# A change to a kernel

A Trainium2 kernel in raw Bass. Each change is traced through the code before it is run; then its result is given, and at the end why.

## The inputs

From the reference program:

~~~python
kernel_name = 'mk_gnn_resnorm_d4_gnn_r8_f1b6bf'
~~~

The reference program's inputs, by name, type and shape:

~~~text
x: float32 [6250, 128]
src: int32 [100000]
dst: int32 [100000]
edge_attr_128: float32 [100000, 128]
L0_gnn_w1: float32 [128, 128]
L0_gnn_b1: float32 [128]
L0_gnn_we: float32 [128, 128]
L0_gnn_be: float32 [128]
L0_gnn_eps: float32 []
L0_gnn_gn_weight: float32 [128]
L0_gnn_gn_bias: float32 [128]
L0_gnn_gn_mean_scale: float32 [128]
L1_gnn_W_w: float32 [128, 128]
L1_gnn_W_b: float32 [128]
L1_gnn_a_w: float32 [256, 1]
L1_gnn_a_b: float32 [1]
L2_gnn_Wq: float32 [128, 128]
L2_gnn_bq: float32 [128]
L2_gnn_Wk: float32 [128, 128]
L2_gnn_bk: float32 [128]
L2_gnn_Wv: float32 [128, 128]
L2_gnn_bv: float32 [128]
L3_gnn_re_w1: float32 [384, 256]
L3_gnn_re_b1: float32 [256]
L3_gnn_re_w2: float32 [256, 128]
L3_gnn_re_b2: float32 [128]
L3_gnn_oe_w1: float32 [128, 256]
L3_gnn_oe_b1: float32 [256]
L3_gnn_oe_w2: float32 [256, 128]
L3_gnn_oe_b2: float32 [128]
L3_gnn_ea_w1: float32 [256, 256]
L3_gnn_ea_b1: float32 [256]
L3_gnn_ea_w2: float32 [256, 128]
L3_gnn_ea_b2: float32 [128]
~~~

## The kernel

This version passes the check below. Parts that the changes do not touch are left out, as marked.

~~~python
from contextlib import ExitStack
import numpy as np
import concourse.bass as bass
from concourse import mybir
from concourse.alu_op_type import AluOpType as ALU
F32 = mybir.dt.float32
BF16 = mybir.dt.bfloat16
I32 = mybir.dt.int32
ACT = mybir.ActivationFunctionType
AX = mybir.AxisListType
P = 128
N, E, D = 6250, 100000, 128
HID = 256
HEADS, HD = 8, 16
NT = 50
NP = NT * P
RT = (N + P - 1) // P
ET = (E + P - 1) // P
EP = ET * P
PAD_NODE = RT * P - 1
G = 4
# ... lines 22 to 32 stand in the diff
    taken = []
# ... lines 34 to 43 left out
def pipeline(eng, iters, per, *stages, lags=None, loads=0):
    lags = lags or range(len(stages))
    last = max(lags)
    begin = loads + per * max(0, -(-(last - loads) // per))
    rounds = (iters * per - begin) // per
    def fixed(turns):
        for t in turns:
            for stage, lag in zip(stages, lags):
                if 0 <= t - lag < iters * per:
                    stage(*divmod(t - lag, per))
    fixed(range(begin))
    with eng.Fori(0, rounds) as m:
        for t in range(begin, begin + per):
# ... lines 57 to 62 stand in the diff
        skip_runtime_bounds_check_because="the step table is clamped to this range when it is made")
    return vals
def phase_tables(nc, k, table0, table, agg):
    with ExitStack() as c:
        sb = lambda n, s, d: c.enter_context(nc.sbuf_tensor(n, s, d))
        sem = semaphores(nc, c, "t_")
# ... lines 69 to 83 left out
        ek = sb("t_ek", [P, 2, SB], I32)
# ... lines 85 to 92 left out
        hi_idx = sb("t_hi_idx", [P, ST], I32)
        loi = sb("t_loi", [P, SB, P], I32)
# ... lines 95 to 101 stand in the diff
        tabled, begun, table_stored = sem("tabled"), sem("begun"), sem("table_stored")
# ... lines 103 to 105 left out
        with nc.Block() as block:
            @block.sync
            def _(sp):
# ... lines 109 to 111 left out
                first = [(k.w["L0_gnn_w1t"][:], k.small["L0_gnn_w1t"]),
                         (k.X[:], k.small["x"].rearrange("(t p) d -> p t d", p=P)),
                         (k.b["L0_gnn_b1"][:], k.small["L0_gnn_b1"].to_broadcast([P, D])),
                         (k.b["L0_gnn_be"][:], k.small["L0_gnn_be"].to_broadcast([P, D])),
# ... lines 116 to 121 stand in the diff
                small += [(k.b[n][:], k.small[n].to_broadcast([P, k.small[n].shape[1]])) for n in ROWS_RESIDENT[2:]]
                small += [(k.kv_b[:, h * D:(h + 1) * D], k.small[n].to_broadcast([P, D]))
# ... lines 124 to 136 left out
                for n in range(2):
                    sp.dma_start(k.ek[n][0:1, :], k.ek_dram[n:n + 1, :]).then_inc(got, 16)
                for g, (at, n) in enumerate(quads):
                    sp.wait_ge(tabled, g + 1)
                    sp.dma_start(flat(table0, at, n), flat(table, at, n)).then_inc(table_stored, 16)
# ... lines 142 to 147 stand in the diff
            @block.gpsimd
            def _(g):
                g.iota(step_i[:], pattern=[[P, SB]], base=0, channel_multiplier=1).then_inc(const, 1)
                g.iota(k.lane_i[:], pattern=[[1, P]], base=0, channel_multiplier=0).then_inc(const, 1)
# ... lines 152 to 160 left out
            def _(v):
                n = [0]
                def link(ins):
                    n[0] += 1
                    ins.then_inc(chain, 1)
                    v.wait_ge(chain, n[0])
# ... lines 167 to 231 left out
                v.sem_inc(conv, 3)
                for j in range(SB):
                    v.wait_ge(turned, 2 * j + 2)
# ... lines 235 to 242 stand in the diff
                link(v.scalar_tensor_tensor(out=alive[:], in0=relf[:], scalar=float(P), in1=alive[:],
# ... lines 244 to 249 stand in the diff
            @block.scalar
            def _(a):
                a.wait_ge(spread, 1)
# ... lines 253 to 298 left out
def phase_linear(nc, k, name, X, W, cols, bias, OUT, tables=(), also=None, scale=1.0, parts=None, extra=(),
                 storing=None, after=None):
    with ExitStack() as c:
        sb = lambda n, s, d: c.enter_context(nc.sbuf_tensor(name + n, s, d))
        sem = semaphores(nc, c, name)
        tile = sb("_tile", [P, NG, 4, P], F32)
        tile_t = sb("_tile_t", [P, NG, 4, P], F32)
        staged, turned, copied, product, added, stored = (
            sem(n) for n in ("_staged", "_turned", "_copied", "_product", "_added", "_stored"))
# ... lines 308 to 320 left out
                def stage(i, j):
                    v.tensor_copy(tile[:, j, 0:SIZES[j], :], X[:, tiles(i, j), :]).then_inc(staged, 1)
# ... lines 323 to 403 left out
    def link(ins):
        n[0] += 1
        ins.then_inc(sem, 1)
        v.wait_ge(sem, n[0])
    return link
class Norm:
# ... lines 410 to 413 left out
        sb = lambda n, s: c.enter_context(nc.sbuf_tensor(name + n, s, F32))
        self.stats = sb("stats", [P, NT, 6])
        self.mean, self.half, self.root, self.shift = (sb(n, [P, NT]) for n in ("mean", "half", "root", "shift"))
        self.counted, self.ask, self.rooted, self.known, self.done, self.scaled = (
            sem(n) for n in ("counted", "ask", "rooted", "known", "done", "scaled"))
    def vector(self, link, v, Y, OUT):
        of_cut = lambda cut: (b[:, cut] for b in (self.mean, self.half, self.root, self.shift))
        for n, cut in enumerate(self.CUTS):
# ... lines 422 to 434 left out
        for n, cut in enumerate(self.CUTS):
# ... lines 436 to 443 left out
    def scalar(self, a, Y, OUT):
        for n, cut in enumerate(self.CUTS):
            a.wait_ge(self.ask, n + 1)
            self.nc.scalar.activation(self.half[:, cut], self.root[:, cut], ACT.Sqrt).then_inc(self.rooted, 1)
        for n, cut in enumerate(self.CUTS):
            a.wait_ge(self.known, n + 1)
            for t in range(cut.start + self.ON_VECTOR, cut.stop):
# ... lines 451 to 535 stand in the diff
                v.wait_ge(marked, 2)
                v.scalar_tensor_tensor(out=hi, in0=hi, scalar=1.0, in1=live, op0=ALU.add, op1=ALU.mult).then_inc(marked, 1)
                v.wait_ge(marked, 3)
# ... lines 539 to 574 stand in the diff
        sb = lambda n, s, d: c.enter_context(nc.sbuf_tensor("n0_" + n, s, d))
        sem = semaphores(nc, c, "n0_")
# ... lines 577 to 634 left out
                    pe.matmul(k.psum[:, n, 0:D], k.ones[:], total[:, n, :], start=True, stop=True).then_inc(have, 1)
# ... lines 636 to 642 stand in the diff
        @block.gpsimd
        def _(g):
            g.tensor_tensor(S2, Hs, a_w[1], ALU.mult).then_inc(multiplied, 1)
        @block.vector
# ... lines 647 to 660 stand in the diff
        at = [0]
# ... lines 662 to 667 left out
        count16 = c.enter_context(nc.sbuf_tensor("o_count16", [P, SB, NT], BF16))
# ... lines 669 to 672 left out
        node, nought = take([P, SB]), take([P, NT])
        table = take([P, SB], I32)
        chain, cast, summed, digits_known, stored, table_known, kept, got = (
            sem(n) for n in ("chain", "cast", "summed", "digits_known", "stored", "table_known", "kept", "got"))
        with nc.Block() as block:
# ... lines 678 to 713 left out
            def _(sp):
# ... lines 715 to 719 left out
                with nc.allow_non_contiguous_dma(reason="a column per block of steps"):
                    sp.dma_start(k.order_dram[0].rearrange("(j p) -> p j", p=P), table).then_inc(kept, 16)
                sp.wait_ge(kept, 16)
# ... lines 723 to 736 stand in the diff
        used += U * NT
        wide = room16[:, used:].bitcast(F32)
        away = wide[:, 0:U * P].rearrange("p (j e) -> p j e", j=PER)
        picked = wide[:, U * P:U * P + U * WIDE].rearrange("p (j q n) -> p j q n", j=PER, q=G8)
        placed = wide[:, U * (P + WIDE):U * (P + WIDE + NT)].rearrange("p (j q n) -> p j q n", j=PER, q=G8)
# ... lines 742 to 747 stand in the diff
        rel_used, lo_used, lo_ready, mask_ready, scored, placed_done, expanded, read, place_read, rows_ready, slot_free = (
            sem(n) for n in ("rel_used", "lo_used", "lo_ready", "mask_ready", "scored", "placed", "expanded", "read",
                             "place_read", "rows_ready", "slot_free"))
        chain, ready, preset, bias_in, sp_turn, pool_turn = (
            sem(n) for n in ("chain", "ready", "preset", "bias_in", "sp_turn", "pool_turn"))
# ... lines 753 to 756 left out
        with nc.Block() as block:
# ... lines 758 to 774 left out
            def _(pe):
# ... lines 776 to 780 left out
                        regs["node"] = load_steps(nc, pe, k.ek[1], i * U, RT - 1)
# ... lines 782 to 787 left out
                def score(i, j):
# ... lines 789 to 791 left out
# ... lines 792 to 800 stand in the diff
                def expand(i, j):
                    n = PER * i + j
# ... lines 803 to 813 stand in the diff
# ... lines 814 to 836 left out
            def _(v):
                link_no = [0]
                def link(ins):
                    link_no[0] += 1
                    ins.then_inc(preset, 1)
                    v.wait_ge(preset, link_no[0])
# ... lines 843 to 845 left out
# ... lines 846 to 853 stand in the diff
                    v.wait_ge(rel_in[j], 16 * i + 16)
                    v.wait_ge(rows_ready, 2 * (PER * i + j) + 2)
                    v.tensor_scalar(is_rel[:, j, :], rel[:, j, :], k.part[:, 0:1], None, ALU.is_equal).then_inc(rel_used, 1)
# ... lines 857 to 902 left out
            def _(g):
                with g.Fori(0, ITERS) as i:
                    for u in range(U):
# ... lines 906 to 908 left out
                        if u % G == 0:
# ... lines 910 to 917 stand in the diff
    with ExitStack() as c:
        sem = semaphores(nc, c, "x_")
# ... lines 920 to 948 left out
def phase_attend(nc, k, by_src, agg, room):
    SLOTS = 8
    TURNS = STEPS // (SLOTS * G)
    with ExitStack() as c:
        sem = semaphores(nc, c, "a_")
# ... lines 954 to 960 stand in the diff
# ... lines 961 to 1000 left out
                def one_hot(i, g):
                    v.wait_ge(group_in[g], 16 * i + 16)
                    v.wait_ge(product, SLOTS * i + g + 1)
                    v.tensor_tensor(oh[:, g], k.lane[:].unsqueeze(1).to_broadcast([P, G, P]),
                                    ring[:, g * G:(g + 1) * G, D + 1:D + 2].to_broadcast([P, G, P]),
                                    ALU.is_equal).then_inc(oh_ready, 1)
# ... lines 1007 to 1009 left out
                        regs["node"] = load_steps(nc, v, k.order, n * G, NT - 1)
# ... lines 1011 to 1020 left out
        sem = semaphores(nc, c, "b_")
# ... lines 1022 to 1032 left out
def phase_heads_edges(nc, k, table, Q3, agg, AW, room, before):
    with ExitStack() as c:
        sb = lambda n, s, d: c.enter_context(nc.sbuf_tensor("h_" + n, s, d))
        sem = semaphores(nc, c, "h_")
        idx = sb("idx", [P, U], I32)
        rows = room[:, 0:U * 2 * D].rearrange("p (u d) -> p u d", d=2 * D)
# ... lines 1039 to 1047 stand in the diff
        oht_ready, oh_ready, product, kq_ready, clipped, weighed, msg_ready, spread, added, zero, chain = (
            sem(n) for n in ("oht_ready", "oh_ready", "product", "kq_ready", "clipped", "weighed", "msg_ready", "spread",
# ... lines 1050 to 1052 left out
        with nc.Block() as block:
# ... lines 1054 to 1077 left out
                        regs["node"] = load_steps(nc, pe, k.ek[1], i * U, RT - 1)
# ... lines 1079 to 1105 left out
            def _(v):
# ... lines 1107 to 1111 left out
                v.sem_inc(msg_ready, GROUPS)
# ... lines 1113 to 1119 stand in the diff
                    v.wait_ge(rel_in[j], 16 * i + 16)
                    v.tensor_scalar(oht[:, j % 2, :], rel[:, j, :], k.part[:, 0:1], None, ALU.is_equal).then_inc(oht_ready, 1)
                def sum_matrix(i, j):
                    v.wait_ge(spread, GROUPS * i + j + 1)
# ... lines 1124 to 1151 left out
                            regs["node"] = load_steps(nc, v, k.ek[1], i * U, RT - 1)
# ... lines 1153 to 1163 left out
        sem = semaphores(nc, c, "g_")
# ... lines 1165 to 1182 left out
def phase_relation_edges(nc, k, table, D3, agg, before):
    with ExitStack() as c:
        sb = lambda n, s, d: c.enter_context(nc.sbuf_tensor("r_" + n, s, d))
        sem = semaphores(nc, c, "r_")
        room = k.X[:].rearrange("p t d -> p (t d)")
        rows = room[:, 0:U * HID].rearrange("p (u d) -> p u d", d=HID)
        msg = room[:, U * HID:U * HID + 2 * G * HID].rearrange("p (h q d) -> p h q d", h=2, d=HID)
# ... lines 1190 to 1196 stand in the diff
        row_in = k.row_in
        idx_ready, pool_turn, sp_turn = sem("idx_ready"), sem("pool_turn"), sem("sp_turn")
        oht_ready, oh_ready, product, summed, msg_ready, spread, added, zero = (
            sem(n) for n in ("oht_ready", "oh_ready", "product", "summed", "msg_ready", "spread", "added", "zero"))
# ... lines 1201 to 1203 left out
        with nc.Block() as block:
# ... lines 1205 to 1235 left out
                        regs["node"] = load_steps(nc, pe, k.ek[1], i * U, RT - 1)
# ... lines 1237 to 1264 left out
            def _(v):
# ... lines 1266 to 1268 left out
                v.sem_inc(summed, 2 * GROUPS)
# ... lines 1270 to 1276 stand in the diff
                    v.wait_ge(rel_in[j], 16 * i + 16)
                    v.tensor_scalar(oht[:, j % 2, :], rel[:, j, :], k.part[:, 0:1], None, ALU.is_equal).then_inc(oht_ready, 1)
# ... lines 1279 to 1297 left out
                def add_sums(q):
                    def add_one(i, j):
                        if j == 0 and q == 0:
                            regs["node"] = load_steps(nc, v, k.ek[1], i * U, RT - 1)
                        n = GROUPS * i + j
                        if q == 0:
                            v.wait_ge(spread, n + 3)
                        t = bass.ds(regs["node"][G * j + q], 1)
                        v.wait_ge(added, G * n + q + 2 * G)
                        v.tensor_tensor(agg[:, t, :], agg[:, t, :], sums(j, q).unsqueeze(1), ALU.add).then_inc(added, 1)
                    return add_one
# ... lines 1309 to 1312 left out
        sb = lambda n, s, d: c.enter_context(nc.sbuf_tensor("u_" + n, s, d))
        sem = semaphores(nc, c, "u_")
# ... lines 1315 to 1329 left out
        weighed, folded, fold_copied, deg_turned, row_made, staged, turned, copied, hidden, active, product, added = (
            sem(n) for n in ("weighed", "folded", "fold_copied", "deg_turned", "row_made", "staged", "turned", "copied",
                             "hidden", "active", "product", "added"))
# ... lines 1333 to 1400 left out
                def stage(i, j):
                    if not (isinstance(i, int) and i == 0):
                        v.wait_ge(x_in[1], 16)
                    v.tensor_copy(tile[j][:, 0, :].rearrange("p (t d) -> p t d", d=P), k.X[:, tiles(i, j), :])
                    for f in range(2):
                        ins = v.tensor_copy(tile[j][:, 1 + f, :].rearrange("p (t d) -> p t d", d=P),
                                            agg[:, tiles(i, j), f * P:(f + 1) * P])
                    ins.then_inc(staged, 1)
# ... lines 1409 to 1431 left out
        sem = semaphores(nc, c, "z_")
# ... lines 1433 to 1461 left out
def build(nc, ap, out):
    k = Kit()
    k.small = ap
    k.ea_t, k.src, k.dst = ap["ea_t"], ap["src"], ap["dst"]
    dram = lambda n, s, d: nc.dram_tensor(n, s, d, kind="Internal").ap()
# ... lines 1467 to 1471 left out
    k.lo_rows = dram("lo_rows", (ST, P), BF16)
    table0 = dram("table0", (NP, D), F32)
# ... lines 1474 to 1480 stand in the diff
        k.psum = c.enter_context(nc.psum_tensor("psum", [P, 8, 512], F32))
        k.lane_i, k.part_i = sb("lane_i", [P, P], I32), sb("part_i", [P, 1], I32)
        k.lane, k.part, k.minus_part = sb("lane", [P, P], F32), sb("part", [P, 1], F32), sb("minus_part", [P, 1], F32)
        k.ident, k.ones = sb("ident", [P, P], F32), sb("ones", [P, P], F32)
        k.earlier, k.ones16, k.worth = sb("earlier", [P, P], BF16), sb("ones16", [P, P], BF16), sb("worth", [P, P], BF16)
        k.worth_of, k.step_no = sb("worth_of", [P, 4], F32), sb("step_no", [P, SB], F32)
        k.hi_rows, k.count = sb("hi_rows", [P, SB, P], BF16), sb("count", [P, SB, ITERS], F32)
# ... lines 1488 to 1496 stand in the diff
        k.kv = sb("w_kv", [P, 2 * D], F32)
        k.b = {n: sb("b_" + n, [P, ap[n].shape[1]], F32) for n in ROWS_RESIDENT}
# ... lines 1499 to 1505 stand in the diff
        k.kv_stored, k.ps_stored = c.enter_context(nc.semaphore("kv_stored")), c.enter_context(nc.semaphore("ps_stored"))
        k.turn_free = c.enter_context(nc.semaphore("turn_free"))
        k.X = sb("X", [P, NT, D], F32)
        R1 = sb("R1", [P, NT, 256], F32)
        r1 = R1[:].rearrange("p t d -> p (t d)")
        half1 = lambda b: r1[:, b * NT * D:(b + 1) * NT * D].rearrange("p (t d) -> p t d", d=D)
        agg = half1(0)
        phase_tables(nc, k, tiled(table0), half1(1), agg)
# ... lines 1514 to 1532 stand in the diff
        stores = phase_linear(nc, k, "l2", k.X[:], k.kv[:], 2 * D, k.kv_b[:], R1[:], tables=[(None, None, tiled(table_kv))],
                              storing=k.kv_stored)
        phase_linear(nc, k, "l3", k.X[:], k.w["L2_gnn_Wq"][:], D, k.b["L2_gnn_bq"][:], upper,
# ... lines 1536 to 1563 stand in the diff
        arrays[name] = np.ascontiguousarray(inputs[name])
    for name in ROWS:
        arrays[name] = np.asarray(inputs[name]).reshape(1, -1)
# ... lines 1567 to 1570 left out
    arrays = layout(inputs)
# ... lines 1572 to 1578 left out
~~~

## The check

Each version is built for the chip and then run in the instruction-level simulator with its race detector on. The run must end, and the outputs must be finite and agree with the reference within bounds. A version can fail by a data race, a semaphore race, a deadlock, NaN or inf, wrong values, a read of memory that it has not written, or a refusal by the build. The simulator fills memory that was never written with NaN and refuses most reads of bytes that still belong to an earlier tile. The race detector takes semaphore waits and drains, with what follows from them, as order. Queue order serves between TensorE's matmuls and transposes, except in the row-tile case below; on another engine it does not order a compute instruction's write after an earlier compute instruction's read, whatever the distance. It also counts as data races, when nothing orders them, two engines on one PSUM bank and 32-partition quadrant, reads included; two matmuls from different row tiles of one tiling mode into one bank and quadrant; and two Pool instructions in which different Q7 cores both read or both write the same 16 partitions, the cores being counted from each operand's start partition. A wait on an engine's compute instruction covers its earlier compute instructions. Most reads of SBUF or PSUM bytes last written under another tensor's name are refused, padding included.

## Change 1, to the kernel above

~~~diff
--- before.py
+++ after.py
@@ -22,11 +22,14 @@
 GROUPS = 4
 U = G * GROUPS
 ITERS = 2 * -(-(ET + RT - 1) // (2 * U))
+RING = 64
+TILE_GROUPS = -(-ET // G)
+CYCLES = -(-ET // U)
+TILE_COLS = (CYCLES + 1) * U
 STEPS = ITERS * U
 SB = -(-(STEPS + U) // P)
 ST = SB * P
 ROW = D + 2
-FAR = float(2 ** 18)
 EPS = 1e-5
 NEG = -3.0e38
 def semaphores(nc, c, prefix):
@@ -57,6 +60,19 @@
             for stage, lag in zip(stages, lags):
                 stage(m + (t - lag) // per, (t - lag) % per)
     fixed(range(begin + rounds * per, iters * per + last))
+def staggered(eng, per, *stages, loads=0):
+    rounds = (min(lag + count for _, lag, count in stages) - loads) // per
+    def fixed(turns):
+        for t in turns:
+            for stage, lag, count in stages:
+                if 0 <= t - lag < count:
+                    stage(*divmod(t - lag, per))
+    fixed(range(loads))
+    with eng.Fori(0, rounds) as m:
+        for t in range(loads, loads + per):
+            for stage, lag, _ in stages:
+                stage(m + (t - lag) // per, (t - lag) % per)
+    fixed(range(loads + rounds * per, max(lag + count for _, lag, count in stages)))
 def load_steps(nc, eng, row, first, top, count=U):
     _, vals = nc.values_load_multi_w_load_instructions(
         row[0:1, bass.ds(first, count)], engines=[eng.engine], min_val=0, max_val=top,
@@ -95,7 +111,7 @@
         loaded, spread, rows, gathered = sem("loaded"), sem("spread"), sem("rows"), k.gathered
         weighted, edges_known, copied = sem("weighted"), sem("edges_known"), sem("copied")
         chain, stored, turned, const, got = sem("chain"), sem("stored"), sem("turned"), sem("const"), sem("got")
-        conv, tables = sem("conv"), sem("tables")
+        conv, tables, idx_in = sem("conv"), sem("tables"), sem("idx_in")
         tile_t = sb("t_tile_t", [P, 2, 4, P], F32)
         b1e = sb("t_b1e", [P, D], F32)
         x_in, x_turned, x_copied, x_product = sem("x_in"), sem("x_turned"), sem("x_copied"), sem("x_product")
@@ -116,6 +132,7 @@
                          (k.one_eps[:], k.small["L0_gnn_eps"].to_broadcast([P, 1]))]
                 for to, of in first:
                     sp.dma_start(to, of).then_inc(x_in, 16)
+                sp.dma_start(k.tile_idx, k.small["src_by_lane"]).then_inc(idx_in, 16)
                 small = [(k.w[n][:].rearrange("p (r d) -> p r d", d=k.small[n].shape[1]),
                           k.small[n].rearrange("(r p) d -> p r d", p=P)) for n in RESIDENT[1:]]
                 small += [(k.kv[:, 0:D], k.small["L2_gnn_Wk"]), (k.kv[:, D:2 * D], k.small["L2_gnn_Wv"])]
@@ -142,6 +159,7 @@
                 sp.wait_ge(conv, 3)
                 sp.dma_start(k.rel_rows.rearrange("(j p) e -> p j e", p=P), relh[:]).then_inc(stored, 16)
                 sp.dma_start(k.lo_rows.rearrange("(j p) e -> p j e", p=P), lof[:]).then_inc(stored, 16)
+                sp.wait_ge(idx_in, 16)
                 sp.wait_ge(stored, 64)
                 sp.wait_ge(got, 32)
                 sp.wait_ge(table_stored, 16 * len(quads))
@@ -235,8 +253,8 @@
                     link(v.tensor_copy(k.rel_cols[:, j * P:(j + 1) * P], k.psum[:, 2 * (j % 2), 0:P]))
                     link(v.tensor_copy(k.src_cols[:, j * P:(j + 1) * P], k.psum[:, 2 * (j % 2) + 1, 0:P]))
                     v.sem_inc(k.turn_free, 1)
-                link(v.tensor_copy(k.src_idx[:], k.src_cols))
-                link(v.tensor_scalar(hi_idx[:], k.src_idx[:], 7, None, ALU.arith_shift_right))
+                link(v.tensor_copy(hi_idx[:], k.src_cols[:]))
+                link(v.tensor_scalar(hi_idx[:], hi_idx[:], 7, None, ALU.arith_shift_right))
                 link(v.tensor_copy(k.hi_cols, hi_idx[:]))
                 link(v.tensor_scalar(srcg[:], srcg[:], 7, None, ALU.arith_shift_right))
                 link(v.tensor_scalar(alive[:], relf[:], 0.0, None, ALU.is_ge))
@@ -244,6 +262,8 @@
                                             op0=ALU.is_lt, op1=ALU.mult))
                 link(v.scalar_tensor_tensor(out=alive[:], in0=srcg[:], scalar=1.0, in1=alive[:], op0=ALU.add, op1=ALU.mult))
                 link(v.tensor_scalar(k.hi_rows[:], alive[:], -1.0, None, ALU.add))
+                v.wait_ge(got, 32)
+                link(v.tensor_scalar(k.slot[:], k.ek[0][:], RING - 1, None, ALU.bitwise_and))
                 v.wait_ge(weighted, 16 * (len(RESIDENT) + len(ROWS_RESIDENT) + 5))
                 link(v.tensor_scalar(k.b["L2_gnn_bq"][:], k.b["L2_gnn_bq"][:], HD ** -0.5, None, ALU.mult))
                 link(v.memset(k.none[:], 0.0))
@@ -451,85 +471,93 @@
                 ins = self.nc.scalar.activation(OUT[:, t, :], Y[:, t, :], ACT.Identity, bias=self.shift[:, t:t + 1],
                                                 scale=self.root[:, t:t + 1])
             ins.then_inc(self.scaled, 1)
-def phase_conv_edges(nc, k, table, agg, room, before, by_src):
+def phase_conv_edges(nc, k, table, agg, room, by_src):
     with ExitStack() as c:
         sb = lambda n, s, d: c.enter_context(nc.sbuf_tensor("c0_" + n, s, d))
         sem = semaphores(nc, c, "c0_")
-        idx = sb("idx", [P, U], I32)
-        ea = room[:, 0:U * P].rearrange("p (u e) -> p u e", e=P)
-        rows = room[:, U * P:U * (P + D)].rearrange("p (u d) -> p u d", d=D)
-        msg = sb("msg", [P, 2, G, D], F32)
+        idx = sb("idx", [P, 2, U], I32)
+        ring = room[:, 0:RING * D].rearrange("p (u d) -> p u d", d=D)
+        rows = room[:, RING * D:(RING + U) * D].rearrange("p (u d) -> p u d", d=D)
+        ea = room[:, (RING + U) * D:(RING + 2 * U) * D].rearrange("p (j e) -> p j e", e=G * P)
         oh = sb("oh", [P, 2, G, P], F32)
-        same_high = sb("same_high", [P, SB, P], BF16)
-        matched, counted, marked, fill_done = sem("matched"), sem("counted"), sem("marked"), sem("fill_done")
-        filled = by_src.rearrange("(t p) d -> p t d", p=P)
-        ea_in = [sem(f"ea_in{u}") for u in range(U)]
+        ea_in = [sem(f"ea_in{j}") for j in range(GROUPS)]
         row_in = k.row_in
         ea_free, row_free, idx_ready, pool_turn = sem("ea_free"), sem("row_free"), sem("idx_ready"), sem("pool_turn")
         product, summed, msg_ready, oh_ready, spread, added = (
             sem(n) for n in ("product", "summed", "msg_ready", "oh_ready", "spread", "added"))
+        same_high = sb("same_high", [P, SB, P], BF16)
+        matched, counted, marked, fill_done = sem("matched"), sem("counted"), sem("marked"), sem("fill_done")
+        filled = by_src[0:STEPS * P, :].rearrange("(t p) d -> p t d", p=P)
+        PER = RING // G
+        TURNS = PER // GROUPS
+        STEP_GROUPS = STEPS // G
+        of_ring = lambda j: ring[:, G * j:G * j + G, :]
         with nc.Block() as block:
             @block.sync
             def _(sp):
-                with sp.Fori(0, ITERS) as i:
-                    tile = load_steps(nc, sp, k.ek[0], i * U, ET - 1)
-                    for u in range(U):
-                        if u % G == 0:
-                            sp.wait_ge(ea_free, GROUPS * i + u // G + 1)
-                        sp.dma_start(ea[:, u, :], k.ea_t[:, bass.ds(tile[u] * P, P)]).then_inc(ea_in[u], 16)
+                def load(i, j):
+                    sp.wait_ge(ea_free, PER * i + j + 1)
+                    sp.dma_start(ea[:, j % GROUPS, :], k.ea_t[:, bass.ds((PER * i + j) * (G * P), G * P)]
+                                 ).then_inc(ea_in[j % GROUPS], 16)
+                staggered(sp, PER, (load, 0, TILE_GROUPS))
             @block.gpsimd
             def _(g):
-                with g.Fori(0, ITERS) as i:
-                    for u in range(U):
-                        if u % G == 0:
-                            g.wait_ge(idx_ready, GROUPS * i + u // G + 1)
-                            g.wait_ge(row_free, GROUPS * i + u // G + 1)
-                            g.sem_inc(pool_turn, 1)
+                def gather(i, j):
+                    if j % GROUPS == 0:
+                        g.wait_ge(idx_ready, TURNS * i + j // GROUPS + 1)
+                    g.wait_ge(row_free, PER * i + j + 1)
+                    g.sem_inc(pool_turn, 1)
+                    for q in range(G):
+                        u = G * (j % GROUPS) + q
                         g.indirect_dma_start(out=rows[:, u, :], out_offset=None, in_=table,
-                                             in_offset=bass.IndirectOffsetOnAxis(ap=idx[:, u:u + 1], axis=0)
+                                             in_offset=bass.IndirectOffsetOnAxis(ap=idx[:, j // GROUPS % 2, u:u + 1], axis=0)
                                              ).then_inc(row_in[u], 16)
+                staggered(g, PER, (gather, 0, TILE_GROUPS))
             @block.tensor
             def _(pe):
                 pe.sem_inc(ea_free, GROUPS)
                 pe.sem_inc(spread, 2)
+                regs = {}
                 def edge_product(i, j):
-                    pe.wait_ge(summed, GROUPS * i + j + 1)
+                    n = PER * i + j
+                    pe.wait_ge(summed, n + 1)
+                    pe.wait_ge(ea_in[j % GROUPS], 16 * (TURNS * i + j // GROUPS) + 16)
                     for q in range(G):
-                        pe.wait_ge(ea_in[G * j + q], 16 * i + 16)
-                        mm = pe.matmul(k.psum[:, j % 2, q * D:(q + 1) * D], ea[:, G * j + q, :], k.w["L0_gnn_wet"][:],
-                                       start=True, stop=True)
-                        if q == G - 1:
-                            mm.then_inc(product, 1)
-                    pe.wait_ge(product, GROUPS * i + j + 1)
+                        mm = pe.matmul(k.psum[:, j % 2, q * D:(q + 1) * D], ea[:, j % GROUPS, q * P:(q + 1) * P],
+                                       k.w["L0_gnn_wet"][:], start=True, stop=True)
+                    mm.then_inc(product, 1)
+                    pe.wait_ge(product, n + 1)
                     pe.sem_inc(ea_free, 1)
                 def sum_into_nodes(i, j):
-                    pe.wait_ge(msg_ready, GROUPS * i + j + 1)
-                    pe.wait_ge(oh_ready, GROUPS * i + j + 1)
-                    pe.wait_ge(added, G * (GROUPS * i + j) + G)
+                    n = PER * i + j
+                    if j % GROUPS == 0:
+                        regs["slot"] = load_steps(nc, pe, k.slot, n * G, RING - 1)
+                    pe.wait_ge(msg_ready, min(n + 1, TILE_GROUPS) if isinstance(n, int) else n + 1)
+                    pe.wait_ge(oh_ready, n + 1)
+                    pe.wait_ge(added, G * n + G)
                     for q in range(G):
-                        mm = pe.matmul(k.psum[:, 2 + j % 2, q * D:(q + 1) * D], oh[:, j % 2, q, :], msg[:, j % 2, q, :],
-                                       start=True, stop=True)
+                        mm = pe.matmul(k.psum[:, 2 + j % 2, q * D:(q + 1) * D], oh[:, j % 2, q, :],
+                                       ring[:, bass.ds(regs["slot"][G * (j % GROUPS) + q], 1), :], start=True, stop=True)
                     mm.then_inc(spread, 1)
-                pipeline(pe, ITERS, GROUPS, edge_product, sum_into_nodes)
+                staggered(pe, PER, (edge_product, 0, TILE_GROUPS), (sum_into_nodes, 1, STEP_GROUPS), loads=1)
             @block.scalar
             def _(a):
-                with a.Fori(0, ITERS) as i:
-                    for j in range(GROUPS):
-                        nc.scalar.dma_start(filled[:, bass.ds(i * U + j * G, G), :],
-                                            k.fill[:].unsqueeze(1).to_broadcast([P, G, ROW])).then_inc(fill_done, 16)
-                        a.wait_ge(summed, GROUPS * i + j + 3)
-                        nc.scalar.activation(msg[:, j % 2], msg[:, j % 2], ACT.Silu).then_inc(msg_ready, 1)
-                a.wait_ge(fill_done, 16 * GROUPS * ITERS)
+                def act(i, j):
+                    a.wait_ge(summed, PER * i + j + 3)
+                    nc.scalar.activation(of_ring(j), of_ring(j), ACT.Silu).then_inc(msg_ready, 1)
+                def fill(i, j):
+                    nc.scalar.dma_start(filled[:, bass.ds((PER * i + j) * G, G), :],
+                                        k.fill[:].unsqueeze(1).to_broadcast([P, G, ROW])).then_inc(fill_done, 16)
+                staggered(a, PER, (act, 0, TILE_GROUPS), (fill, 0, STEP_GROUPS))
+                a.wait_ge(fill_done, 16 * STEP_GROUPS)
             @block.vector
             def _(v):
                 v.sem_inc(summed, 2)
                 v.sem_inc(row_free, GROUPS)
                 v.sem_inc(added, 2 * G)
-                def stage(i, j):
-                    v.tensor_copy(idx[:, G * j:G * j + G], k.src_idx[:, bass.ds(i * U + G * j, G)]).then_inc(idx_ready, 1)
-                for j in range(GROUPS):
-                    stage(0, j)
-                rel, hi, live = k.rel_cols[:], k.hi_cols, msg[:].rearrange("p a q d -> p (a q d)")[:, 0:ST]
+                for n in range(2):
+                    v.tensor_copy(idx[:, n, :], k.tile_idx[:, n * U:(n + 1) * U]).then_inc(idx_ready, 1)
+                rel, hi, live = k.rel_cols[:], k.hi_cols, oh[:].rearrange("p a q d -> p (a q d)")[:, 0:ST]
                 v.tensor_scalar(live, rel, 0.0, None, ALU.is_ge).then_inc(marked, 1)
                 v.wait_ge(marked, 1)
                 v.scalar_tensor_tensor(out=live, in0=rel, scalar=float(P), in1=live, op0=ALU.is_lt, op1=ALU.mult).then_inc(marked, 1)
@@ -539,36 +567,47 @@
                 v.tensor_scalar(hi, hi, -1.0, None, ALU.add).then_inc(marked, 1)
                 v.wait_ge(marked, 4)
                 def match_high(i, j):
-                    if j == 0:
-                        v.tensor_scalar(same_high[:], k.hi_rows[:], k.lane[:, bass.ds(i, 1)], None, ALU.is_equal).then_inc(matched, 1)
+                    if j % GROUPS == 0:
+                        v.tensor_scalar(same_high[:], k.hi_rows[:], k.lane[:, bass.ds(TURNS * i + j // GROUPS, 1)], None,
+                                        ALU.is_equal).then_inc(matched, 1)
                 def count_high(i, j):
-                    if j == 2:
-                        v.wait_ge(matched, i + 1)
-                        v.tensor_reduce(k.count[:, :, bass.ds(i, 1)], same_high[:], AX.X, ALU.add).then_inc(counted, 1)
-                def front(i, j):
-                    v.wait_ge(spread, GROUPS * i + j + 1)
+                    if j % GROUPS == 2:
+                        n = TURNS * i + j // GROUPS
+                        v.wait_ge(matched, n + 1)
+                        v.tensor_reduce(k.count[:, :, bass.ds(n, 1)], same_high[:], AX.X, ALU.add).then_inc(counted, 1)
+                def one_hot(i, j):
+                    n = PER * i + j
+                    v.wait_ge(spread, n + 1)
                     v.tensor_tensor(oh[:, j % 2], k.lane[:].unsqueeze(1).to_broadcast([P, G, P]),
-                                    k.rel_cols[:, bass.ds(i * U + G * j, G)].unsqueeze(2).to_broadcast([P, G, P]),
+                                    k.rel_cols[:, bass.ds(n * G, G)].unsqueeze(2).to_broadcast([P, G, P]),
                                     ALU.is_equal).then_inc(oh_ready, 1)
-                    v.wait_ge(product, GROUPS * i + j + 1)
+                def message(i, j):
+                    n = PER * i + j
+                    v.wait_ge(product, n + 1)
                     for q in range(G):
-                        v.wait_ge(row_in[G * j + q], 16 * i + 16 * (before + 1))
-                    v.tensor_tensor(msg[:, j % 2].rearrange("p q d -> p (q d)"), k.psum[:, j % 2, :],
-                                    rows[:, G * j:G * j + G, :].rearrange("p q d -> p (q d)"), ALU.add).then_inc(summed, 1)
-                    v.wait_ge(summed, GROUPS * i + j + 3)
+                        v.wait_ge(row_in[G * (j % GROUPS) + q], 16 * (TURNS * i + j // GROUPS) + 16)
+                    v.tensor_tensor(of_ring(j).rearrange("p q d -> p (q d)"), k.psum[:, j % 2, :],
+                                    rows[:, G * (j % GROUPS):G * (j % GROUPS) + G, :].rearrange("p q d -> p (q d)"),
+                                    ALU.add).then_inc(summed, 1)
+                    v.wait_ge(summed, n + 3)
                     v.sem_inc(row_free, 1)
-                    stage(i + 1, j)
+                def next_idx(i, j):
+                    n = TURNS * i + j // GROUPS + 2
+                    if j % GROUPS == GROUPS - 1 and not (isinstance(n, int) and n >= CYCLES):
+                        v.tensor_copy(idx[:, j // GROUPS % 2, :], k.tile_idx[:, bass.ds(n * U, U)]).then_inc(idx_ready, 1)
                 regs = {}
-                def back(i, j):
-                    if j == 0:
-                        regs["node"] = load_steps(nc, v, k.ek[1], i * U, RT - 1)
-                    v.wait_ge(spread, GROUPS * i + j + 3)
+                def add_sums(i, j):
+                    n = PER * i + j
+                    if j % GROUPS == 0:
+                        regs["node"] = load_steps(nc, v, k.ek[1], n * G, RT - 1)
+                    v.wait_ge(spread, n + 3)
                     for q in range(G):
-                        t = regs["node"][G * j + q]
-                        v.wait_ge(added, G * (GROUPS * i + j) + q + 2 * G)
+                        t = regs["node"][G * (j % GROUPS) + q]
+                        v.wait_ge(added, G * n + q + 2 * G)
                         v.tensor_tensor(agg[:, bass.ds(t, 1), :], agg[:, bass.ds(t, 1), :],
                                         k.psum[:, 2 + j % 2:3 + j % 2, q * D:(q + 1) * D], ALU.add).then_inc(added, 1)
-                pipeline(v, ITERS, GROUPS, match_high, front, back, count_high, lags=(0, 0, 1, 0), loads=1)
+                staggered(v, PER, (match_high, 0, STEP_GROUPS), (one_hot, 0, STEP_GROUPS), (message, 0, TILE_GROUPS),
+                          (next_idx, 0, TILE_GROUPS), (add_sums, 1, STEP_GROUPS), (count_high, 0, STEP_GROUPS), loads=1)
                 v.wait_ge(counted, ITERS)
 def phase_conv_nodes(nc, k, Y, S1):
     with ExitStack() as c:
@@ -636,7 +675,6 @@
 def phase_scores_nodes(nc, k, Hs, S, S2):
     with ExitStack() as c:
         sem = semaphores(nc, c, "s1_")
-        score = c.enter_context(nc.sbuf_tensor("s1_score", [P, 2, NT], F32))
         chain, multiplied = sem("chain"), sem("multiplied")
         block = c.enter_context(nc.Block())
         a_w = [k.b["L1_gnn_a_w"][:, n * D:(n + 1) * D].unsqueeze(1).to_broadcast([P, NT, D]) for n in range(2)]
@@ -647,14 +685,9 @@
         def _(v):
             link = vector_chain(chain, v)
             link(v.tensor_tensor(S, Hs, a_w[0], ALU.mult))
-            link(v.tensor_reduce(score[:, 0, :], S, AX.X, ALU.add))
+            link(v.tensor_reduce(k.src_score[:], S, AX.X, ALU.add))
             v.wait_ge(multiplied, 1)
-            link(v.tensor_reduce(score[:, 1, :], S2, AX.X, ALU.add))
-            for n, parts in enumerate((k.src_score, k.dst_score)):
-                for part in range(3):
-                    link(v.tensor_copy(parts[:, :, part], score[:, n, :]))
-                    if part < 2:
-                        link(v.tensor_tensor(score[:, n, :], score[:, n, :], parts[:, :, part], ALU.subtract))
+            link(v.tensor_reduce(k.dst_score[:, :, 0], S2, AX.X, ALU.add))
 def phase_order(nc, k, room):
     with ExitStack() as c:
         sem = semaphores(nc, c, "o_")
@@ -723,14 +756,15 @@
                 sp.dma_start(k.order[0:1, :], k.order_dram[0:1, :]).then_inc(got, 16)
                 sp.wait_ge(got, 16)
                 sp.wait_ge(stored, 48)
-def phase_permute(nc, k, H3, scores, by_src, room, room16):
+def phase_permute(nc, k, H, scores, by_src, room, room16):
     G8 = 8
     PER = U // G8
-    WIDE = NT + 3
+    WIDE = NT + 1
     with ExitStack() as c:
         sem = semaphores(nc, c, "p_")
-        rel, lo, is_rel, is_lo = (room16[:, n * U * P:(n + 1) * U * P].rearrange("p (j e) -> p j e", j=PER) for n in range(4))
-        used = 4 * U * P
+        rel, lo = (room16[:, n * U * P:(n + 1) * U * P].rearrange("p (j e) -> p j e", j=PER) for n in range(2))
+        is_rel, is_lo = (room16[:, n * U * P:(n + 2) * U * P].bitcast(F32).rearrange("p (j e) -> p j e", j=PER) for n in (2, 4))
+        used = 6 * U * P
         mask = room16[:, used:used + U * WIDE].rearrange("p (j q n) -> p j q n", j=PER, q=G8)
         used += U * WIDE
         digits = room16[:, used:used + U * NT].rearrange("p (j n) -> p j n", j=PER)
@@ -742,6 +776,8 @@
         rows = room[:, 0:U * ROW].rearrange("p (u d) -> p u d", d=ROW)
         pen, far = (room[:, U * ROW + n * ST:U * ROW + (n + 1) * ST] for n in range(2))
         idx = c.enter_context(nc.sbuf_tensor("p_idx", [P, U], I32))
+        spill = room[:, U * ROW + 2 * ST:U * ROW + 2 * ST + P]
+        slot_of = room[:, U * ROW + 2 * ST + P:U * ROW + 2 * ST + 2 * P].bitcast(I32)
         part = c.enter_context(nc.sbuf_tensor("p_part", [P, 4, U], F32))
         rel_in, lo_in, digit_in = ([sem(f"{n}_in{j}") for j in range(PER)] for n in ("rel", "lo", "digit"))
         row_out = k.row_out
@@ -792,9 +828,7 @@
                     pe.wait_ge(read, n + 1)
                     for q in range(G8):
                         cols = k.psum[:, j, q * WIDE:(q + 1) * WIDE]
-                        for p in range(3):
-                            pe.matmul(cols[:, 0:NT], is_lo[:, j, q * P:(q + 1) * P], k.src_score[:, :, p],
-                                      start=(p == 0), stop=(p == 2))
+                        pe.matmul(cols[:, 0:NT], is_lo[:, j, q * P:(q + 1) * P], k.src_score[:], start=True, stop=True)
                         mm = pe.matmul(cols[:, NT:WIDE], is_rel[:, j, q * P:(q + 1) * P],
                                        k.dst_score[:, bass.ds(regs["node"][G8 * j + q], 1), :], start=True, stop=True)
                     mm.then_inc(scored, 1)
@@ -803,11 +837,9 @@
                     for h in range(2):
                         pe.wait_ge(rows_ready, 2 * n + h + 1)
                         for q in range(G * h, G * h + G):
-                            for p in range(3):
-                                mm = pe.matmul(k.psum[:, 4 + 2 * j + h, (q % G) * D:(q % G + 1) * D],
-                                               is_rel[:, j, q * P:(q + 1) * P],
-                                               H3[:, bass.ds(regs["node"][G8 * j + q], 1), p, :],
-                                               start=(p == 0), stop=(p == 2))
+                            mm = pe.matmul(k.psum[:, 4 + 2 * j + h, (q % G) * D:(q % G + 1) * D],
+                                           is_rel[:, j, q * P:(q + 1) * P], H[:, bass.ds(regs["node"][G8 * j + q], 1), :],
+                                           start=True, stop=True)
                         mm.then_inc(expanded, 1)
                 pipeline(pe, ITERS, PER, place, score, expand, lags=(0, 0, 0))
             @block.scalar
@@ -846,8 +878,14 @@
                 v.sem_inc(read, PER)
                 v.sem_inc(place_read, PER)
                 v.memset(mask[:, :, :, NT:WIDE], 1.0)
-                link(v.tensor_scalar(far, k.hi_cols, 0.0, FAR, ALU.is_lt, ALU.mult))
-                link(v.scalar_tensor_tensor(out=pen, in0=k.src_cols, scalar=float(N), in1=far, op0=ALU.is_ge, op1=ALU.add))
+                link(v.tensor_scalar(slot_of, k.lane_i[:], U - 1, None, ALU.bitwise_and))
+                link(v.tensor_copy(spill, slot_of))
+                link(v.tensor_scalar(spill, spill, float(P), None, ALU.mult))
+                link(v.tensor_scalar(spill, spill, k.part[:, 0:1], float(STEPS * P), ALU.add, ALU.add))
+                link(v.scalar_tensor_tensor(out=far.rearrange("p (b e) -> p b e", e=P),
+                                            in0=k.hi_cols.rearrange("p (b e) -> p b e", e=P), scalar=0.0,
+                                            in1=spill.unsqueeze(1).to_broadcast([P, SB, P]), op0=ALU.is_lt, op1=ALU.mult))
+                link(v.scalar_tensor_tensor(out=pen, in0=k.src_cols[:], scalar=float(N), in1=far, op0=ALU.is_ge, op1=ALU.add))
                 link(v.tensor_scalar(pen, pen, 0.0, NEG, ALU.is_gt, ALU.mult))
                 v.wait_ge(bias_in, 16)
                 def matrices(i, j):
@@ -910,8 +948,7 @@
                             g.wait_ge(rows_ready, 2 * n + u % G8 // G + 1 + 2 * PER)
                             g.sem_inc(pool_turn, 1)
                         g.indirect_dma_start(out=by_src, out_offset=bass.IndirectOffsetOnAxis(ap=idx[:, u:u + 1], axis=0),
-                                             in_=rows[:, u, :], in_offset=None,
-                                             bounds_check=STEPS * P - 1, oob_is_err=False).then_inc(row_out[u], 16)
+                                             in_=rows[:, u, :], in_offset=None).then_inc(row_out[u], 16)
                 for u in range(U):
                     g.wait_ge(row_out[u], 16 * ITERS)
 def phase_softmax(nc, k, scores):
@@ -954,7 +991,7 @@
         ring = room[:, 0:SLOTS * G * ROW].rearrange("p (s d) -> p s d", d=ROW)
         oh = room[:, SLOTS * G * ROW:SLOTS * G * (ROW + P)].rearrange("p (b q e) -> p b q e", b=SLOTS, q=G)
         weight = c.enter_context(nc.sbuf_tensor("a_weight", [P, SLOTS, G], F32))
-        tiled = by_src.rearrange("(t p) d -> p t d", p=P)
+        tiled = by_src[0:STEPS * P, :].rearrange("(t p) d -> p t d", p=P)
         group_in = [sem(f"group_in{n}") for n in range(SLOTS)]
         weighed, scaled, oh_ready, product, added, zero = (
             sem(n) for n in ("weighed", "scaled", "oh_ready", "product", "added", "zero"))
@@ -1039,9 +1076,10 @@
         rel = sb("rel", [P, GROUPS, G * P], BF16)
         oht = sb("oht", [P, 2, G * P], BF16)
         oh = sb("oh", [P, 2, G, P], F32)
-        kq = sb("kq", [P, G, D], F32)
         score = sb("score", [P, 2, G, HEADS], F32)
-        msg = room[:, U * 2 * D:U * 2 * D + 2 * G * AW].rearrange("p (b q w) -> p b q w", b=2, q=G)
+        used = U * 2 * D + 2 * G * AW
+        msg = room[:, U * 2 * D:used].rearrange("p (b q w) -> p b q w", b=2, q=G)
+        kq = room[:, used:used + G * D].rearrange("p (q d) -> p q d", d=D)
         rel_in = [sem(f"rel_in{n}") for n in range(GROUPS)]
         row_in = k.row_in
         idx_ready, pool_turn, sp_turn = sem("idx_ready"), sem("pool_turn"), sem("sp_turn")
@@ -1113,7 +1151,7 @@
                 v.sem_inc(spread, 2)
                 v.sem_inc(added, 2 * G)
                 def stage(i, j):
-                    v.tensor_copy(idx[:, G * j:G * j + G], k.src_idx[:, bass.ds(i * U + G * j, G)]).then_inc(idx_ready, 1)
+                    v.tensor_copy(idx[:, G * j:G * j + G], k.src_cols[:, bass.ds(i * U + G * j, G)]).then_inc(idx_ready, 1)
                 for j in range(GROUPS):
                     stage(0, j)
                 def expand_matrix(i, j):
@@ -1190,7 +1228,7 @@
         idx = sb("idx", [P, U], I32)
         ea = sb("ea", [P, U, P], F32)
         rel = sb("rel", [P, GROUPS, G * P], BF16)
-        oht = sb("oht", [P, 2, G * P], BF16)
+        oht = k.early_cols[:, 2 * G * P:3 * G * P].bitcast(BF16).rearrange("p (b e) -> p b e", b=2)
         oh = k.early_cols[:, 0:2 * G * P].rearrange("p (b q e) -> p b q e", b=2, q=G)
         ea_in = [sem(f"ea_in{u}") for u in range(U)]
         rel_in = [sem(f"rel_in{n}") for n in range(GROUPS)]
@@ -1270,7 +1308,7 @@
                 v.sem_inc(spread, 2)
                 v.sem_inc(added, 2 * G)
                 def stage(i, j):
-                    v.tensor_copy(idx[:, G * j:G * j + G], k.src_idx[:, bass.ds(i * U + G * j, G)]).then_inc(idx_ready, 1)
+                    v.tensor_copy(idx[:, G * j:G * j + G], k.src_cols[:, bass.ds(i * U + G * j, G)]).then_inc(idx_ready, 1)
                 for j in range(GROUPS):
                     stage(0, j)
                 def expand_matrix(i, j):
@@ -1474,7 +1512,7 @@
     table_kv = dram("table_kv", (NP, 2 * D), F32)
     table_ps = dram("table_ps", (NP, HID), F32)
     x_dram = dram("x_dram", (NP, D), F32)
-    by_src = dram("by_src", (STEPS * P, ROW), F32)
+    by_src = dram("by_src", ((STEPS + U) * P, ROW), F32)
     tiled = lambda t: t.rearrange("(t p) d -> p t d", p=P)
     with ExitStack() as c:
         sb = lambda n, s, d: c.enter_context(nc.sbuf_tensor(n, s, d))
@@ -1488,9 +1526,11 @@
         k.soft, k.fill = sb("soft", [P, 8], F32), sb("fill", [P, ROW], F32)
         k.degree = sb("degree", [P, NT], F32)
         k.is_node = sb("is_node", [P, NT - RT + 1], F32)
-        k.rel_cols, k.src_idx = sb("rel_cols", [P, ST], F32), sb("src_idx", [P, ST], I32)
-        k.early_cols = sb("early_cols", [P, 2 * ST], F32)
-        k.src_cols, k.hi_cols = k.early_cols[:, 0:ST], k.early_cols[:, ST:2 * ST]
+        k.rel_cols, k.src_cols = sb("rel_cols", [P, ST], F32), sb("src_cols", [P, ST], F32)
+        k.early_cols = sb("early_cols", [P, ST + TILE_COLS], F32)
+        k.hi_cols, k.tile_idx = k.early_cols[:, 0:ST], k.early_cols[:, ST:].bitcast(I32)
+        k.slot = sb("slot", [1, ST], I32)
+        k.order = k.slot
         k.ek = [sb("edge_tile", [1, ST], I32), sb("node_tile", [1, ST], I32)]
         k.one_eps = sb("one_eps", [P, 1], F32)
         k.w = {n: sb("w_" + n, [P, ap[n].shape[0] // P * ap[n].shape[1]], F32) for n in RESIDENT}
@@ -1499,7 +1539,7 @@
         k.kv_b = sb("b_kv", [P, 2 * D], F32)
         k.w_out, k.b_hid = sb("w_out", [P, 2, D], F32), sb("b_hid", [P, 2], F32)
         k.b_out, k.re_b2 = sb("b_out", [P, D], F32), sb("re_b2", [P, 1], F32)
-        k.table_b, k.none = sb("b_table", [P, D], F32), sb("b_none", [P, HID], F32)
+        k.table_b, k.none = sb("b_table", [P, D], F32), sb("b_none", [P, 1], F32)
         k.row_in = [c.enter_context(nc.semaphore(f"row_in{u}")) for u in range(U)]
         k.row_out = [c.enter_context(nc.semaphore(f"row_out{u}")) for u in range(U)]
         k.gathered = c.enter_context(nc.semaphore("gathered"))
@@ -1514,19 +1554,18 @@
         R3 = sb("R3", [P, NT * 3 * 256], BF16)
         r3 = R3[:].bitcast(F32)
         half3 = lambda b: r3[:, b * NT * D:(b + 1) * NT * D].rearrange("p (t d) -> p t d", d=D)
-        phase_conv_edges(nc, k, table0, agg, r3[:, NT * D:], 0, by_src)
+        phase_conv_edges(nc, k, table0, agg, r3, by_src)
         phase_conv_nodes(nc, k, agg, half1(1))
         upper = r3[:, 3 * NT * D // 2:][:, 0:NT * D].rearrange("p (t d) -> p t d", d=D)
         H3 = R3[:, 0:NT * 3 * D].rearrange("p (t n d) -> p t n d", n=3, d=D)
-        phase_linear(nc, k, "l1", k.X[:], k.w["L1_gnn_W_w"][:], D, k.b["L1_gnn_W_b"][:], half1(0), also=half1(1), parts=H3)
+        phase_linear(nc, k, "l1", k.X[:], k.w["L1_gnn_W_w"][:], D, k.b["L1_gnn_W_b"][:], half3(0))
         with ExitStack() as c1:
-            k.src_score = c1.enter_context(nc.sbuf_tensor("src_score", [P, NT, 3], BF16))
-            k.dst_score = c1.enter_context(nc.sbuf_tensor("dst_score", [P, NT, 3], BF16))
-            k.order = c1.enter_context(nc.sbuf_tensor("order", [1, ST], I32))
-            scores = r3[:, 3 * NT * D // 2:][:, 0:ST]
-            phase_scores_nodes(nc, k, half1(1), half1(0), upper)
+            k.src_score = c1.enter_context(nc.sbuf_tensor("src_score", [P, NT], F32))
+            k.dst_score = c1.enter_context(nc.sbuf_tensor("dst_score", [P, NT, 1], F32))
+            scores = r3[:, NT * D:][:, 0:ST]
+            phase_scores_nodes(nc, k, half3(0), half1(0), half1(1))
             phase_order(nc, k, r1)
-            phase_permute(nc, k, H3, scores, by_src, r1, R3[:, 3 * NT * D + 2 * ST:])
+            phase_permute(nc, k, half3(0), scores, by_src, r1, R3[:, 2 * NT * D + 2 * ST:])
             phase_softmax(nc, k, scores)
             phase_attend(nc, k, by_src, half1(0), r3)
         phase_attend_nodes(nc, k, half1(0), r3[:, 0:NT * D].rearrange("p (t d) -> p t d", d=D))
@@ -1536,28 +1575,31 @@
                      scale=HD ** -0.5, parts=H3, after=(k.kv_stored, stores))
         AW = D + HEADS + 1
         agg2 = r1[:, 0:NT * AW].rearrange("p (t w) -> p t w", w=AW)
-        phase_heads_edges(nc, k, table_kv, H3, agg2, AW, r3[:, 3 * NT * D // 2:], ITERS)
+        phase_heads_edges(nc, k, table_kv, H3, agg2, AW, r3[:, 3 * NT * D // 2:], CYCLES)
         phase_heads_nodes(nc, k, agg2, AW, half3(0), half3(1))
         w1 = k.w["L3_gnn_re_w1"]
-        stores = phase_linear(nc, k, "l4", k.X[:], w1[:, 0:HID], HID, k.none[:], R1[:], tables=[(None, None, tiled(table_ps))],
+        stores = phase_linear(nc, k, "l4", k.X[:], w1[:, 0:HID], HID, k.none[:].to_broadcast([P, HID]), R1[:], tables=[(None, None, tiled(table_ps))],
                               extra=[(tiled(x_dram), k.X[:])], storing=k.ps_stored)
         D3 = R3[:].rearrange("p (t n d) -> p t n d", n=3, d=HID)
         phase_linear(nc, k, "l5", k.X[:], w1[:, HID:2 * HID], HID, k.b["L3_gnn_re_b1"][:], R1[:], parts=D3,
                      extra=[(w1[:, 0:HID], ap["L3_gnn_ea_w1"][0:D, :]), (k.kv[:], ap["L3_gnn_ea_w1"][D:2 * D, :]),
                             (k.kv_b[:], ap["L3_gnn_re_w2t"])], after=(k.ps_stored, stores))
-        phase_relation_edges(nc, k, table_ps, D3, R1[:], 2 * ITERS)
+        phase_relation_edges(nc, k, table_ps, D3, R1[:], CYCLES + ITERS)
         phase_update_nodes(nc, k, tiled(x_dram), R1[:], half3(0), r3[:, NT * D:])
         phase_last_norm(nc, k, half3(0), out)
 def layout(inputs):
     x = np.zeros((NP, D), np.float32)
     x[:N] = inputs["x"]
-    ea_t = np.zeros((D, EP), np.float32)
+    ea_t = np.zeros((D, TILE_GROUPS * G * P), np.float32)
     ea_t[:, :E] = np.asarray(inputs["edge_attr_128"]).T
     arrays = {"x": x, "ea_t": ea_t}
     for name in ("src", "dst"):
         padded = np.full((EP,), PAD_NODE, np.int32)
         padded[:E] = inputs[name]
         arrays[name] = padded.reshape(ET, P)
+    of_tiles = np.full((TILE_COLS * P,), PAD_NODE, np.int32)
+    of_tiles[:E] = inputs["src"]
+    arrays["src_by_lane"] = np.ascontiguousarray(of_tiles.reshape(TILE_COLS, P).T)
     for to, of in TRANSPOSED.items():
         arrays[to] = np.ascontiguousarray(np.asarray(inputs[of]).T)
     for name in AS_THEY_ARE:
~~~

### Trace

1. Hunks in order.
 - Constants: RT=49, ET=782, ITERS=52, STEPS=832, ST=896. New: RING=64, TILE_GROUPS=196, CYCLES=49, TILE_COLS=800. FAR is removed.
 - `staggered` is added.
 - `phase_tables`: `idx_in`, a DMA into `k.tile_idx`, `hi_idx` taken from `src_cols`, and `k.slot`.
 - `phase_conv_edges`: each edge tile is computed once into a 64-slot ring. `idx`, `ea`, `oh`, PSUM banks 0-3 and most semaphores are re-indexed.
 - Scores and permute: fp32 in place of three bf16 parts, and spill rows in place of a bounds check.
 - Attend: `by_src[0:STEPS*P]`.
 - Heads and relation: `kq` and `oht` move; `idx` comes from `src_cols`.
 - Build: `early_cols` is 1696 wide, `order` aliases `slot`, `none` is [P,1], and the `before` counts change. Layout: wider `ea_t`, and `src_by_lane`.

2. Loop bounds of `staggered`.
 - PE: min(196, 209)-1 = 195, so 12 rounds. Turn 0 is fixed, turns 1..192 loop, 193..208 are fixed. Looped sums reach n=191, so the dynamic `msg_ready` wait is at most 192. The tail clamps it to 196, and exactly 196 activations occur.
 - `regs["slot"]` is loaded at `j % GROUPS == 0`. The loop's first sum has j=0 and so does turn 193 (n=192), so no turn uses stale registers.
 - Vector also runs 12 rounds from turn 1. SP, Pool and ScalarE run 12 rounds from turn 0, with tails from 192.

3. Do `ea` and `rows` match their counts?
 - Load n waits `ea_free >= n+1` with 4 preset, so product n-4 is complete. The product waits `16*(n//4)+16` on its own slot's semaphore. At n=195 columns 99840..100351 are read; the new `ea_t` has 784*128=100352.
 - Gather n waits `row_free >= n+1` with 4 preset, so message n-4 is complete. 196 groups give every `row_in[u]` exactly 49 increments, matching `CYCLES` and `CYCLES + ITERS` downstream.

4. Can `next_idx` overwrite indices in use? Cycle c's last message has waited for all its gathers before cycle c+2 goes into the same parity; TURNS=4 keeps the parity equal to `j // GROUPS % 2`. The largest looped n is 44+3+2=49, reading columns 784..799 of 800. At turn 195, n=50 is skipped. Cycle 48 is staged after cycle 46, in time for gathers 192..195.

5. Ring reuse. Message n overwrites tiles 4n-64..4n-61. `one_hot(n)` precedes it on Vector and waits `spread >= n+1` with 2 preset, so sums through n-2 are complete. Group n-1 starts at step 4n-4. Step count ET+RT-1 implies tile plus node equals step, with node at most 48, so its oldest tile is 4n-52. That clears 4n-61 by nine. The lines building `k.ek` are left out. Newest tiles: a step's tile is at most 4n+3 and `msg_ready >= n+1` covers it. ScalarE's in-place write of group n-16 is covered by sum n-2's own wait.

6. PSUM. Product n waits `summed >= n+1` with 2 preset, so message n-2 has left bank n%2. Sum n waits `added >= 4n+4` with 8 preset, so adds through n-2 have left bank 2+n%2. Banks stay disjoint between engines.

7. `same_high` once messages stop at turn 195. Does anything order `match_high` at turn 200 after `count_high` at 198? At turn 199, `add_sums(198)` with q=1 waits for its q=0 add, issued after that reduction. A wait covers earlier Vector instructions, so the write is ordered. Before the tail, `v.wait_ge(summed, n + 3)` does it as well.

8. `live` now borrows `oh`: 896 of 1024 columns. `v.wait_ge(marked, 4)` ends its use before the first one-hot.

9. Tables. `v.wait_ge(got, 32)`: could SP be waiting on Vector at that point? The two `ek` DMAs stand before SP's `tabled` and `conv` waits; earlier SP lines are left out. SP's own later `wait_ge(got, 32)` shows 32 is the total. `tile_idx` occupies columns 896..1695 of `early_cols`, disjoint from `hi_cols`, and SP waits on `idx_in` before the block ends.

10. Permute layout. `room16` starts at 14592 of 38400 bf16, leaving 23808. Matrices take 12288, mask 816, digits 800. The fp32 rest is 4952, with 2048+816+800=3664 used. Score columns are 8*51=408, within a 512-word bank. `is_lo`, `is_rel`, `H` and both scores are fp32, so the printed matmuls have matching operands. `place` is left out; the resident bf16 `worth` and `earlier` suggest it does not use `is_lo`, but no printed line decides it.

11. Spill rows. `spill` is 128*(lane&15)+p+106496, at most 108543, exact in fp32 and the last row of `by_src`'s 848*128. Dead lanes have hi=-1. With no mask match their placed term should be 0; that sum is in left-out lines. Rows are distinct per u and lane, and repeats for the same u sit behind reuse of `rows[:, u]`. Fill and attend stay within the first STEPS*P rows. R1 use is 2080+1792+256=4128 of 12800.

12. Moved buffers.
 - Conv uses 96*128=12288 of 19200 fp32 columns of R3, and R3 holds nothing live yet.
 - Scores read `half3(0)` and write both R1 halves.
 - `kq` ends at 5704 of 9600.
 - `oht` is `early_cols` 1024..1535, past `oh`, when `tile_idx` is dead; Vector rewrites it before PE reads.
 - `k.order` is DMA-written over `slot` after conv's last slot load.
 - `src_cols` now survives to the relation phase.

13. Space: persistent memory grows by 3584-384-1020=2180 bytes. Heads and relation each give back 2048, and conv loses `msg`. The full total cannot be formed. Four 16-value loads now sit in one loop body on PE and Vector; the Trainium skill does not say how many registers an engine has.

14. Weighing: no printed line yields a fault. The riskiest new access is the dynamic ring read by PE while Vector refills slots; `v.wait_ge(spread, n + 1)` with the 48-step bound closes it. The residue is register or space limits and the unseen `place`. The forecast is a pass.

Verdict before the run: it passes the check (chance of passing: 75 in 100).

### Result

The version passed the check. It also gave the right result on a Trainium2 chip.

## Why change 1 passed

A near version failed with a data race:

~~~text
RaceCondition: Single-core race (core 0)
WRITE(by_src) without proper synchronization with prior op WRITE(by_src) that updates row_out0 to 832, but this WRITE only waited on row_out0 >= 816. Both are SDMA packets (numbered per (queue, engine) ring, over the whole run, in the order their producers registered them): prior is packet #1614 on SWDGE queue 0 (qPoolDynamic) engine 0; current is packet #1628 on SWDGE queue 0 (qPoolDynamic) engine 0: same ring (engine 0), but no packet from #1614 up to (not including) #1628 carries DMB or WB, and a bit on the later packet itself orders nothing before it. Remedy: DMB or WB on the earlier packe [cut]
[cut]
~~~

From that version to this one:

~~~diff
--- before.py
+++ after.py
@@ -777,5 +777,6 @@
         pen, far = (room[:, U * ROW + n * ST:U * ROW + (n + 1) * ST] for n in range(2))
         idx = c.enter_context(nc.sbuf_tensor("p_idx", [P, U], I32))
-        spill = c.enter_context(nc.sbuf_tensor("p_spill", [P, 1], F32))
+        spill = room[:, U * ROW + 2 * ST:U * ROW + 2 * ST + P]
+        slot_of = room[:, U * ROW + 2 * ST + P:U * ROW + 2 * ST + 2 * P].bitcast(I32)
         part = c.enter_context(nc.sbuf_tensor("p_part", [P, 4, U], F32))
         rel_in, lo_in, digit_in = ([sem(f"{n}_in{j}") for j in range(PER)] for n in ("rel", "lo", "digit"))
@@ -878,7 +879,11 @@
                 v.sem_inc(place_read, PER)
                 v.memset(mask[:, :, :, NT:WIDE], 1.0)
-                link(v.tensor_scalar(spill[:], k.part[:, 0:1], float(STEPS * P), None, ALU.add))
-                link(v.scalar_tensor_tensor(out=far, in0=k.hi_cols, scalar=0.0, in1=spill[:].to_broadcast([P, ST]),
-                                            op0=ALU.is_lt, op1=ALU.mult))
+                link(v.tensor_scalar(slot_of, k.lane_i[:], U - 1, None, ALU.bitwise_and))
+                link(v.tensor_copy(spill, slot_of))
+                link(v.tensor_scalar(spill, spill, float(P), None, ALU.mult))
+                link(v.tensor_scalar(spill, spill, k.part[:, 0:1], float(STEPS * P), ALU.add, ALU.add))
+                link(v.scalar_tensor_tensor(out=far.rearrange("p (b e) -> p b e", e=P),
+                                            in0=k.hi_cols.rearrange("p (b e) -> p b e", e=P), scalar=0.0,
+                                            in1=spill.unsqueeze(1).to_broadcast([P, SB, P]), op0=ALU.is_lt, op1=ALU.mult))
                 link(v.scalar_tensor_tensor(out=pen, in0=k.src_cols[:], scalar=float(N), in1=far, op0=ALU.is_ge, op1=ALU.add))
                 link(v.tensor_scalar(pen, pen, 0.0, NEG, ALU.is_gt, ALU.mult))
@@ -1508,5 +1513,5 @@
     table_ps = dram("table_ps", (NP, HID), F32)
     x_dram = dram("x_dram", (NP, D), F32)
-    by_src = dram("by_src", (STEPS * P + P, ROW), F32)
+    by_src = dram("by_src", ((STEPS + U) * P, ROW), F32)
     tiled = lambda t: t.rearrange("(t p) d -> p t d", p=P)
     with ExitStack() as c:
~~~

The place most easily broken is where `phase_permute` sends dead lanes. `bounds_check=STEPS * P - 1, oob_is_err=False` is gone, so every dead lane now writes a real row of `by_src`.

The near version gave each dead lane row `STEPS*P + p` whatever the slot. Its message fits: 832 = 16*52 is `row_out[0]` after slot 0's last scatter, and 816 = 16*51 is the trip before. The current write comes after slot 0's last one, so it belongs to another slot, which the message does not name. Two slots meet in such a row wherever both have a dead lane on the same partition.

The passing lines take `k.lane_i & (U - 1)`, multiply by 128 and add p and 106496. Column b*128+e is step b*128+e, and 16 divides 128, so `e & 15` is the slot u. Rows are 106496 + 128u + p, ending at 108543, the last of 848*128. Two slots can no longer meet in a spill row. The same slot's next trip has to be ordered after the earlier scatter's completion, here by a wait on `row_out[u]`; that line is left out, but the 816 in the message shows such a wait.

The deciding rule, in the message and in the Trainium skill's DMA page, is that sharing an engine and queue does not order two DMA writes.

The trace in hindsight. The forecast was right. Step 11 decided it: `Rows are distinct per u and lane`, with repeats of one slot behind the reuse of `rows[:, u]`; its range to 108543 recounts. Step 11's reuse order and its zero placed term, step 10's `place` operands, and step 5's `k.ek` order rested on left-out lines. The result settles the doubts of step 13: the version built, so space and the four 16-value loads per loop body fit. It also settles `place`. Step 14 named the ring as the riskiest access; the near version broke at the spill rows instead, which step 11 had already closed.

To carry over. When a scatter stops dropping dead lanes by a bounds check and writes them to spare DRAM rows, check that scatters in flight together on separate semaphores never name the same spare row, and that each repeat of a row is ordered after the earlier scatter's completion, as here by a wait on its semaphore.
